# Denser packing of the pairwise-dot matrix into five contraction chunks, with half-table low splits, start-up memsets moved between engines, and a finer interleaving of the layer steps

A Trainium2 kernel in raw Bass, reviewed for correctness before it was run.

## The reference

~~~python
import numpy as np
import jax
import jax.numpy as jnp
def _softmax(x, axis=-1):
    return jax.nn.softmax(x, axis=axis)
def _gelu(x):
    return jax.nn.gelu(x, approximate=True)
def _silu(x):
    return jax.nn.silu(x)
def _sigmoid(x):
    return jax.nn.sigmoid(x)
def _layernorm(x, axis=-1, eps=1e-05):
    m = jnp.mean(x, axis=axis, keepdims=True)
    v = jnp.var(x, axis=axis, keepdims=True)
    return (x - m) / jnp.sqrt(v + eps)
def _scatter_add(tgt, idx, src, axis=0):
    return tgt.at[idx].add(src)
def _segment_sum(src, seg, n):
    return jax.ops.segment_sum(src, seg, n)
kernel_name = 'mk_dlrm_tower_d1_rec_r8_502266'
def setup_inputs(seed: int=0):
    np.random.seed(seed)
    _w = jnp.asarray
    def _rec_inputs():
        import jax
        import jax.numpy as jnp
        _tk = jax.random.key(seed)
        ids = jnp.stack([jax.random.randint(jax.random.fold_in(_tk, 200 + f), (512,), 0, v, jnp.int32) for f, v in enumerate([1000, 12500, 1250, 1000, 1000, 1000, 125000, 1000, 1250, 12500, 1250, 1000, 12500, 12500, 12500, 1000, 12500, 1000, 1000, 1000, 12500, 1000, 1250, 1250, 1250, 1250])], axis=1)
        tbl_0 = 0.05 * jax.random.normal(jax.random.fold_in(_tk, 500 + 0), (1000, 128), jnp.float32)
        tbl_1 = 0.05 * jax.random.normal(jax.random.fold_in(_tk, 500 + 1), (12500, 128), jnp.float32)
        tbl_2 = 0.05 * jax.random.normal(jax.random.fold_in(_tk, 500 + 2), (1250, 128), jnp.float32)
        tbl_3 = 0.05 * jax.random.normal(jax.random.fold_in(_tk, 500 + 3), (1000, 128), jnp.float32)
        tbl_4 = 0.05 * jax.random.normal(jax.random.fold_in(_tk, 500 + 4), (1000, 128), jnp.float32)
        tbl_5 = 0.05 * jax.random.normal(jax.random.fold_in(_tk, 500 + 5), (1000, 128), jnp.float32)
        tbl_6 = 0.05 * jax.random.normal(jax.random.fold_in(_tk, 500 + 6), (125000, 128), jnp.float32)
        tbl_7 = 0.05 * jax.random.normal(jax.random.fold_in(_tk, 500 + 7), (1000, 128), jnp.float32)
        tbl_8 = 0.05 * jax.random.normal(jax.random.fold_in(_tk, 500 + 8), (1250, 128), jnp.float32)
        tbl_9 = 0.05 * jax.random.normal(jax.random.fold_in(_tk, 500 + 9), (12500, 128), jnp.float32)
        tbl_10 = 0.05 * jax.random.normal(jax.random.fold_in(_tk, 500 + 10), (1250, 128), jnp.float32)
        tbl_11 = 0.05 * jax.random.normal(jax.random.fold_in(_tk, 500 + 11), (1000, 128), jnp.float32)
        tbl_12 = 0.05 * jax.random.normal(jax.random.fold_in(_tk, 500 + 12), (12500, 128), jnp.float32)
        tbl_13 = 0.05 * jax.random.normal(jax.random.fold_in(_tk, 500 + 13), (12500, 128), jnp.float32)
        tbl_14 = 0.05 * jax.random.normal(jax.random.fold_in(_tk, 500 + 14), (12500, 128), jnp.float32)
        tbl_15 = 0.05 * jax.random.normal(jax.random.fold_in(_tk, 500 + 15), (1000, 128), jnp.float32)
        tbl_16 = 0.05 * jax.random.normal(jax.random.fold_in(_tk, 500 + 16), (12500, 128), jnp.float32)
        tbl_17 = 0.05 * jax.random.normal(jax.random.fold_in(_tk, 500 + 17), (1000, 128), jnp.float32)
        tbl_18 = 0.05 * jax.random.normal(jax.random.fold_in(_tk, 500 + 18), (1000, 128), jnp.float32)
        tbl_19 = 0.05 * jax.random.normal(jax.random.fold_in(_tk, 500 + 19), (1000, 128), jnp.float32)
        tbl_20 = 0.05 * jax.random.normal(jax.random.fold_in(_tk, 500 + 20), (12500, 128), jnp.float32)
        tbl_21 = 0.05 * jax.random.normal(jax.random.fold_in(_tk, 500 + 21), (1000, 128), jnp.float32)
        tbl_22 = 0.05 * jax.random.normal(jax.random.fold_in(_tk, 500 + 22), (1250, 128), jnp.float32)
        tbl_23 = 0.05 * jax.random.normal(jax.random.fold_in(_tk, 500 + 23), (1250, 128), jnp.float32)
        tbl_24 = 0.05 * jax.random.normal(jax.random.fold_in(_tk, 500 + 24), (1250, 128), jnp.float32)
        tbl_25 = 0.05 * jax.random.normal(jax.random.fold_in(_tk, 500 + 25), (1250, 128), jnp.float32)
        _rk = jax.random.fold_in(_tk, 7)
        r_dense_features = -0.000520686 + 1.00062 * jax.random.normal(jax.random.fold_in(_rk, 101), (512, 128), jnp.float32)
        W_top1 = 0.0405887 * jax.random.normal(jax.random.fold_in(_tk, 801), (607, 512), jnp.float32)
        W_top2 = 0.0441942 * jax.random.normal(jax.random.fold_in(_tk, 802), (512, 256), jnp.float32)
        W_top3 = 0.0625 * jax.random.normal(jax.random.fold_in(_tk, 803), (256, 1), jnp.float32)
        b_top1 = jnp.zeros((512,), jnp.float32)
        b_top2 = jnp.zeros((256,), jnp.float32)
        return (r_dense_features, ids, tbl_0, tbl_1, tbl_2, tbl_3, tbl_4, tbl_5, tbl_6, tbl_7, tbl_8, tbl_9, tbl_10, tbl_11, tbl_12, tbl_13, tbl_14, tbl_15, tbl_16, tbl_17, tbl_18, tbl_19, tbl_20, tbl_21, tbl_22, tbl_23, tbl_24, tbl_25, W_top1, b_top1, W_top2, b_top2, W_top3)
    r_dense_features, ids, tbl_0, tbl_1, tbl_2, tbl_3, tbl_4, tbl_5, tbl_6, tbl_7, tbl_8, tbl_9, tbl_10, tbl_11, tbl_12, tbl_13, tbl_14, tbl_15, tbl_16, tbl_17, tbl_18, tbl_19, tbl_20, tbl_21, tbl_22, tbl_23, tbl_24, tbl_25, W_top1, b_top1, W_top2, b_top2, W_top3 = _rec_inputs()
    def _L0_rec_setup():
        import jax, jax.numpy as jnp
        import numpy as np
        B, F, D = (2048, 26, 128)
        key = jax.random.key(seed)
        k1, k2 = jax.random.split(key)
        dense_features = jax.random.normal(k1, (B, D), dtype=jnp.float32)
        sparse_values = jax.random.normal(k2, (B, F, D), dtype=jnp.float32)
        return {'dense_features': dense_features, 'sparse_values': sparse_values}
    _L0_rec_all = _L0_rec_setup()
    _L0_rec_in = {k: v for k, v in _L0_rec_all.items() if k in ()}
    del _L0_rec_all
    return {'r_dense_features': r_dense_features, 'ids': ids, 'tbl_0': tbl_0, 'tbl_1': tbl_1, 'tbl_2': tbl_2, 'tbl_3': tbl_3, 'tbl_4': tbl_4, 'tbl_5': tbl_5, 'tbl_6': tbl_6, 'tbl_7': tbl_7, 'tbl_8': tbl_8, 'tbl_9': tbl_9, 'tbl_10': tbl_10, 'tbl_11': tbl_11, 'tbl_12': tbl_12, 'tbl_13': tbl_13, 'tbl_14': tbl_14, 'tbl_15': tbl_15, 'tbl_16': tbl_16, 'tbl_17': tbl_17, 'tbl_18': tbl_18, 'tbl_19': tbl_19, 'tbl_20': tbl_20, 'tbl_21': tbl_21, 'tbl_22': tbl_22, 'tbl_23': tbl_23, 'tbl_24': tbl_24, 'tbl_25': tbl_25, 'W_top1': W_top1, 'b_top1': b_top1, 'W_top2': W_top2, 'b_top2': b_top2, 'W_top3': W_top3}
def reference(r_dense_features, ids, tbl_0, tbl_1, tbl_2, tbl_3, tbl_4, tbl_5, tbl_6, tbl_7, tbl_8, tbl_9, tbl_10, tbl_11, tbl_12, tbl_13, tbl_14, tbl_15, tbl_16, tbl_17, tbl_18, tbl_19, tbl_20, tbl_21, tbl_22, tbl_23, tbl_24, tbl_25, W_top1, b_top1, W_top2, b_top2, W_top3):
    import jax
    import jax.numpy as jnp
    def _L0_rec_ref(dense_features, sparse_values):
        import jax, jax.numpy as jnp
        import numpy as np
        B, F, D = (2048, 26, 128)
        sd = jnp.einsum('bfd,bd->bf', sparse_values, dense_features)
        ss = jnp.einsum('bfd,bgd->bfg', sparse_values, sparse_values)
        iu, ju = jnp.triu_indices(F, k=1)
        pairs = ss[:, iu, ju]
        return jnp.concatenate([dense_features, sd, pairs], axis=1)
    e = jnp.stack([tbl_0[ids[:, 0]], tbl_1[ids[:, 1]], tbl_2[ids[:, 2]], tbl_3[ids[:, 3]], tbl_4[ids[:, 4]], tbl_5[ids[:, 5]], tbl_6[ids[:, 6]], tbl_7[ids[:, 7]], tbl_8[ids[:, 8]], tbl_9[ids[:, 9]], tbl_10[ids[:, 10]], tbl_11[ids[:, 11]], tbl_12[ids[:, 12]], tbl_13[ids[:, 13]], tbl_14[ids[:, 14]], tbl_15[ids[:, 15]], tbl_16[ids[:, 16]], tbl_17[ids[:, 17]], tbl_18[ids[:, 18]], tbl_19[ids[:, 19]], tbl_20[ids[:, 20]], tbl_21[ids[:, 21]], tbl_22[ids[:, 22]], tbl_23[ids[:, 23]], tbl_24[ids[:, 24]], tbl_25[ids[:, 25]]], axis=1)
    z = _L0_rec_ref(r_dense_features, e)
    z = z.reshape(z.shape[0], -1)
    h = jnp.concatenate([z, r_dense_features], axis=1)
    h = jnp.maximum(h @ W_top1 + b_top1, 0.0)
    h = jnp.maximum(h @ W_top2 + b_top2, 0.0)
    y = h @ W_top3
    return y
_drawn_inputs = setup_inputs
def setup_inputs(seed=0):
    import zlib
    import numpy as np
    out = dict(_drawn_inputs(seed))
    spreads = {'b_top1': (0.0, 0.1), 'b_top2': (0.0, 0.1)}
    factors = {}
    for name, (base, spread) in spreads.items():
        noise = np.random.default_rng([zlib.crc32(name.encode()), seed]).standard_normal(out[name].shape)
        drawn = base * np.exp(spread * noise) if base else spread * noise
        out[name] = jnp.asarray(drawn.astype(out[name].dtype))
    for name, factor in factors.items():
        out[name] = (out[name] * factor).astype(out[name].dtype)
    return out
~~~

## The kernel before

This version passed the check below.

~~~python
from contextlib import ExitStack
import concourse.bass as bass
from concourse import mybir
BATCH = 512
FEATURES = 26
DIM = 128
TILE = 128
TILES = BATCH // TILE
HIDDEN1 = 512
HIDDEN2 = 256
SLOT_PITCH = 32
ONEHOT_TABLES = [0, 3, 4, 5, 7, 11, 15, 17, 18, 19, 21]
ONEHOT_ROWS = 1000
ROW_CHUNKS = 8
ROW_PARTS = ONEHOT_ROWS // ROW_CHUNKS
ROW_PIECES = [(0, 112), (112, ROW_PARTS)]
TABLE_BUFFERS = 3
ID_ROWS = 32
IDS_AHEAD = 2
SLOTS = FEATURES + 1
GATHERED_TABLES = [f for f in range(FEATURES) if f not in ONEHOT_TABLES]
N_ONEHOT = len(ONEHOT_TABLES)
N_GATHERED = len(GATHERED_TABLES)
DENSE_SLOT = N_ONEHOT
FIRST_GATHERED_SLOT = N_ONEHOT + 1
SLOT_FEATURE = ONEHOT_TABLES + [FEATURES] + GATHERED_TABLES
COLUMNS = SLOTS - 1
PAIR_CHUNKS = -(-COLUMNS // 4)
def dlrm_tower(nc, gather_ids, onehot_ids, spread, tables, dense_t, w_pairs, w_dense, small, w2, identity,
               out):
    F32, I32 = mybir.dt.float32, mybir.dt.int32
    F16, F32R = mybir.dt.float16, mybir.dt.float32r
    ALU, ACT = mybir.AluOpType, mybir.ActivationFunctionType
    BATCH_T = 4
    BATCHES = -(-N_GATHERED // BATCH_T)
    BATCH_SIZE = [min(BATCH_T, N_GATHERED - BATCH_T * b) for b in range(BATCHES)]
    GROUP = 4
    GROUPS = TILE // GROUP
    WARMING = 48
    CHUNKS1 = HIDDEN1 // 128
    CHUNKS2 = HIDDEN2 // 128
    BANK_BLOCKS = CHUNKS1 - 1
    ctx = ExitStack()
    with ctx:
        def sb(name, shape, dt=F32):
            return ctx.enter_context(nc.sbuf_tensor(name, shape, dt))
        def pb(name, shape):
            return ctx.enter_context(nc.psum_tensor(name, shape, F32))
        def sem(name):
            return ctx.enter_context(nc.semaphore(name))
        gather_idx = sb("gather_idx", [128, TILES, N_GATHERED], I32)
        rows = sb("rows", [128, 2, N_GATHERED, DIM])
        embT = sb("embT", [128, BATCH, SLOT_PITCH])
        pairs = sb("pairs", [128, 2, PAIR_CHUNKS, TILE])
        ident = sb("ident", [128, 128])
        ids_i = sb("ids_i", [ID_ROWS, BATCH], I32)
        ids_f = sb("ids_f", [128, BATCH], F16)
        spread_f = sb("spread_f", [128, N_ONEHOT, ROW_PARTS], F16)
        ids_h = sb("ids_h", [ROW_PARTS, N_ONEHOT, BATCH], F16)
        warmed = sb("warmed", [128, 128], F16)
        zeros = sb("zeros", [128, 128], F16)
        table = sb("table", [ROW_PARTS, TABLE_BUFFERS, ROW_CHUNKS, DIM])
        high = sb("high", [ROW_PARTS, 2, ROW_CHUNKS, DIM], F32R)
        low = sb("low", [ROW_PARTS, 2, ROW_CHUNKS, DIM], F32R)
        onehot = sb("onehot", [ROW_PARTS, 2, ROW_CHUNKS, BATCH], F32R)
        denseT = sb("denseT", [128, BATCH])
        wp = sb("wp", [128, PAIR_CHUNKS, HIDDEN1])
        wd = sb("wd", [128, 2, HIDDEN1])
        w2s = sb("w2s", [128, CHUNKS1, HIDDEN2])
        smalls = sb("smalls", [128, CHUNKS1 + 2 * CHUNKS2])
        b1s, b2s = smalls[:, 0:CHUNKS1], smalls[:, CHUNKS1:CHUNKS1 + CHUNKS2]
        w3s = smalls[:, CHUNKS1 + CHUNKS2:CHUNKS1 + 2 * CHUNKS2]
        h1 = sb("h1", [128, 2, CHUNKS1, TILE])
        h2 = sb("h2", [128, 2, CHUNKS2, TILE])
        y = sb("y", [1, BATCH])
        turned = [pb(f"turned{i}", [128, BATCH_T, TILE]) for i in range(2)]
        dots = pb("dots", [128, GROUPS, SLOT_PITCH])
        mlp = [[pb(f"mlp{s}_{i}", [128, 512]) for i in range(2)] for s in range(2)]
        half = BATCH // SLOT_PITCH
        relative = [mlp[1][i] for i in range(2)]
        selected = [dots[:, half * i:half * (i + 1), :].rearrange("p a b -> p (a b)") for i in range(2)]
        gather_ids_loaded = sem("gather_ids_loaded")
        ident_loaded = sem("ident_loaded")
        spread_loaded = sem("spread_loaded")
        onehot_ids_loaded = sem("onehot_ids_loaded")
        first_loaded = [sem(f"first_loaded{i}") for i in range(2)]
        table_loaded = [sem(f"table_loaded{i}") for i in range(TABLE_BUFFERS)]
        mlp_loaded = sem("mlp_loaded")
        dense_loaded = sem("dense_loaded")
        gathered = [[sem(f"gathered{i}_{b}") for b in range(BATCHES)] for i in range(2)]
        zeros_ready = sem("zeros_ready")
        ids_padded = sem("ids_padded")
        ids_converted = sem("ids_converted")
        ids_spread = sem("ids_spread")
        ids_relative = sem("ids_relative")
        high_ready = sem("high_ready")
        low_ready = sem("low_ready")
        onehot_ready = sem("onehot_ready")
        table_selected = sem("table_selected")
        table_placed = sem("table_placed")
        dense_placed = sem("dense_placed")
        weights_added = sem("weights_added")
        transposed = sem("transposed")
        batch_placed = [sem("batch_placed_act"), sem("batch_placed_dve")]
        pairs_zeroed = sem("pairs_zeroed")
        dots_done = sem("dots_done")
        dots_copied = [sem("dots_copied_act"), sem("dots_copied_dve")]
        layer1_done = sem("layer1_done")
        h1_ready = [sem("h1_ready_act"), sem("h1_ready_dve")]
        layer2_done = sem("layer2_done")
        h2_ready = [sem("h2_ready_act"), sem("h2_ready_dve")]
        layer3_done = sem("layer3_done")
        y_ready = sem("y_ready")
        stored = sem("stored")
        def parts(i):
            return [(0, ROW_CHUNKS // 2), (ROW_CHUNKS // 2, ROW_CHUNKS)] if i == 0 else [(0, ROW_CHUNKS)]
        def parts_before(i, chunk=0):
            return sum(len(parts(n)) for n in range(i)) + sum(first <= chunk for first, _ in parts(i))
        def parts_of(i):
            return sum(len(parts(n)) for n in range(i))
        def loads_of(i):
            return i // TABLE_BUFFERS + (i % TABLE_BUFFERS > 0)
        NAMES = {"T": "table", "D": "dots", "B": "batch", "P": "dense", "L": "layer1", "M": "layer2", "Y": "layer3",
                 "X": "mixed"}
        STEPS = [(NAMES[w[0]], *map(int, w[1:].split("."))) for w in """
            T0 T1 B0.0 T2 B0.1 T3 T4 B0.2 T5 B0.3 T6 B1.0 T7 B1.1 T8 B1.2 T9 B1.3 T10
            D0 P0 B2.0 P1 B2.1 X0 B2.2 M0 B2.3 Y0
            X1 P2 B3.0 B3.1 M1 B3.2 Y1 B3.3
            X2 P3 M2 L3 Y2 M3 Y3""".split()]
        def batch_no(t, b):
            return t * BATCHES + b
        def batch_placer(n):
            return 0 if n < 2 * BATCHES else n % 2
        def placed_by(engine, n):
            return sum(batch_placer(b) == engine for b in range(n))
        MLP_LOADS = [(smalls[:, :], small), (wd[:, :, :], w_dense), (w2s[:, :, :], w2)]
        MLP_LOADS += [(wp[:, c:last, :], w_pairs[:, c:last, :]) for c, last in ((0, 4), (4, PAIR_CHUNKS))]
        MLP_LOADED = 16 * len(MLP_LOADS)
        block = ctx.enter_context(nc.Block())
        @block.sync
        def _(sp):
            def load_rows(i, first, last, done):
                rows_of_part = tables[ONEHOT_TABLES[i]][:, :].rearrange("(p c) d -> p c d", c=ROW_CHUNKS)
                for a, b in ROW_PIECES:
                    sp.dma_start(table[a:b, i % TABLE_BUFFERS, first:last, :], rows_of_part[a:b, first:last, :]
                                 ).then_inc(done, 16)
            def load_table(i):
                if i >= TABLE_BUFFERS:
                    sp.wait_ge(low_ready, parts_of(i - TABLE_BUFFERS + 1))
                load_rows(i, 0, ROW_CHUNKS, table_loaded[i % TABLE_BUFFERS])
            def load_weights(n):
                dst, src = MLP_LOADS[n]
                sp.dma_start(dst, src).then_inc(mlp_loaded, 16)
            sp.dma_start(gather_idx[:, :, :], gather_ids).then_inc(gather_ids_loaded, 16)
            for n, (first, last) in enumerate(parts(0)):
                load_rows(0, first, last, first_loaded[n])
            load_table(1)
            load_table(2)
            sp.dma_start(ident[:, :], identity).then_inc(ident_loaded, 16)
            load_table(3)
            load_table(4)
            sp.dma_start(denseT[:, :], dense_t).then_inc(dense_loaded, 16)
            load_table(5)
            for n in range(len(MLP_LOADS)):
                load_table(6 + n)
                load_weights(n)
            sp.wait_ge(y_ready, TILES)
            sp.dma_start(out, y[0:1, :]).then_inc(stored, 16)
            sp.wait_ge(stored, 16)
        @block.gpsimd
        def _(pool):
            nc.gpsimd.memset(pairs[:, :, :, :], 0.0).then_inc(pairs_zeroed, 1)
            pool.wait_ge(gather_ids_loaded, 16)
            for t in range(TILES):
                for n in range(N_GATHERED):
                    b = n // BATCH_T
                    if t >= 2 and n % BATCH_T == 0:
                        pool.wait_ge(transposed, batch_no(t - 2, b) + 1)
                    pool.indirect_dma_start(
                        out=rows[:, t % 2, n, :], out_offset=None, in_=tables[GATHERED_TABLES[n]][:, :],
                        in_offset=bass.IndirectOffsetOnAxis(ap=gather_idx[:, t, n:n + 1], axis=0),
                    ).then_inc(gathered[t % 2][b], 16)
        def hidden(t, m):
            return mlp[t % 2][m // BANK_BLOCKS][:, (m % BANK_BLOCKS) * TILE:(m % BANK_BLOCKS + 1) * TILE]
        def place_batch(eng, copy, engine, t, b):
            eng.wait_ge(transposed, batch_no(t, b) + 1)
            n, s = BATCH_SIZE[b], FIRST_GATHERED_SLOT + BATCH_T * b
            bank = turned[batch_no(t, b) % 2]
            copy(embT[:, t * TILE:(t + 1) * TILE, s:s + n].rearrange("p b s -> p s b"),
                 bank[:, 0:n, :]).then_inc(batch_placed[engine], 1)
        def copy_dots(eng, copy, engine, t, parts_of_tile):
            eng.wait_ge(dots_done, t + 1)
            if t == 0:
                eng.wait_ge(pairs_zeroed, 1)
            if t >= 2:
                eng.wait_ge(layer1_done, 2 * (t - 1))
            for j in parts_of_tile:
                block_of_j = dots[32 * j:32 * j + COLUMNS, :, 0:COLUMNS]
                for r in range(4):
                    chunks = -(-(COLUMNS - r) // 4)
                    last = copy(pairs[32 * r:32 * r + COLUMNS, t % 2, 0:chunks, GROUPS * j:GROUPS * (j + 1)],
                                block_of_j[:, :, r::4].rearrange("p g c -> p c g"))
            if parts_of_tile[-1] == 2 * engine + 1:
                last.then_inc(dots_copied[engine], 1)
        @block.scalar
        def _(act):
            def copy(dst, src):
                return nc.scalar.copy(dst, src)
            def relate_ids(i):
                act.wait_ge(ids_spread, i + 1)
                nc.scalar.copy(ids_h[:, i, :], relative[i % 2][0:ROW_PARTS, :]).then_inc(ids_relative, 1)
            def split_high(i):
                for n, (first, last) in enumerate(parts(i)):
                    if i == 0:
                        act.wait_ge(first_loaded[n], 16 * len(ROW_PIECES))
                    else:
                        act.wait_ge(table_loaded[i % TABLE_BUFFERS], 16 * len(ROW_PIECES) * loads_of(i))
                    if i >= 2:
                        act.wait_ge(table_selected, i - 1)
                    nc.scalar.copy(high[:, i % 2, first:last, :], table[:, i % TABLE_BUFFERS, first:last, :]
                                   ).then_inc(high_ready, 1)
            def step(kind, t, i=0):
                if kind == "table":
                    if t + IDS_AHEAD < N_ONEHOT:
                        relate_ids(t + IDS_AHEAD)
                    if t + 2 < N_ONEHOT:
                        split_high(t + 2)
                    act.wait_ge(table_selected, t + 1)
                    nc.scalar.copy(embT[:, :, t], selected[t % 2]).then_inc(table_placed, 1)
                elif kind == "batch" and batch_placer(batch_no(t, i)) == 0:
                    place_batch(act, copy, 0, t, i)
                elif kind == "dots":
                    copy_dots(act, copy, 0, t, (0, 1))
                elif kind in ("mixed", "layer1"):
                    act.wait_ge(layer1_done, 2 * t + 1)
                    for m in range(BANK_BLOCKS):
                        last = nc.scalar.activation(h1[:, t % 2, m, :], hidden(t, m), ACT.Relu, bias=b1s[:, m:m + 1])
                    last.then_inc(h1_ready[0], 1)
                    if kind == "mixed":
                        copy_dots(act, copy, 0, t + 1, (0, 1))
                elif kind == "layer2":
                    act.wait_ge(layer2_done, CHUNKS2 * t + 1)
                    nc.scalar.activation(h2[:, t % 2, 0, :], mlp[t % 2][0][:, 0:TILE], ACT.Relu,
                                         bias=b2s[:, 0:1]).then_inc(h2_ready[0], 1)
            act.dma_start(ids_i[:, :], onehot_ids).then_inc(onehot_ids_loaded, 16)
            act.dma_start(spread_f[0:ID_ROWS, :, :], spread).then_inc(spread_loaded, 16)
            act.wait_ge(zeros_ready, 1)
            nc.scalar.activation(warmed[:, :], zeros[:, :], ACT.Identity)
            act.wait_ge(onehot_ids_loaded, 16)
            nc.scalar.copy(ids_f[0:ID_ROWS, :], ids_i[:, :]).then_inc(ids_converted, 1)
            relate_ids(0)
            split_high(0)
            relate_ids(1)
            split_high(1)
            for s in STEPS:
                step(*s)
        @block.vector
        def _(dve):
            def copy(dst, src):
                return nc.vector.tensor_copy(dst, src)
            def make_onehot(i, first, last):
                if i >= 2:
                    dve.wait_ge(table_selected, i - 1)
                dve.wait_ge(ids_relative, i + 1)
                for c in range(first, last):
                    nc.vector.tensor_scalar(onehot[:, i % 2, c, :], ids_h[:, i, :], float(c),
                                            None, ALU.is_equal).then_inc(onehot_ready, 1)
            def split_low(i, first, last):
                dve.wait_ge(high_ready, parts_before(i, first))
                if i >= 2:
                    dve.wait_ge(table_selected, i - 1)
                nc.vector.tensor_tensor(low[:, i % 2, first:last, :], table[:, i % TABLE_BUFFERS, first:last, :],
                                        high[:, i % 2, first:last, :].bitcast(F32), ALU.subtract
                                        ).then_inc(low_ready, 1)
            def step(kind, t, i=0):
                if kind == "table":
                    if t + 1 < N_ONEHOT:
                        make_onehot(t + 1, 0, 2)
                        split_low(t + 1, 0, ROW_CHUNKS)
                        make_onehot(t + 1, 2, ROW_CHUNKS)
                    if t == 2:
                        dve.wait_ge(dense_loaded, 16)
                        nc.vector.tensor_copy(embT[:, :, DENSE_SLOT], denseT[:, :]).then_inc(dense_placed, 1)
                    if t + 1 == N_ONEHOT:
                        dve.wait_ge(mlp_loaded, MLP_LOADED)
                        nc.vector.tensor_tensor(wd[:, 0, :], wd[:, 0, :], wd[:, 1, :], ALU.add
                                                ).then_inc(weights_added, 1)
                elif kind == "batch" and batch_placer(batch_no(t, i)) == 1:
                    place_batch(dve, copy, 1, t, i)
                elif kind == "dots":
                    copy_dots(dve, copy, 1, t, (2, 3))
                elif kind in ("mixed", "layer1"):
                    if kind == "mixed":
                        copy_dots(dve, copy, 1, t + 1, (2,))
                    dve.wait_ge(layer1_done, 2 * (t + 1))
                    for m in range(BANK_BLOCKS, CHUNKS1):
                        last = nc.vector.tensor_scalar(h1[:, t % 2, m, :], hidden(t, m), b1s[:, m:m + 1], 0.0,
                                                       ALU.add, ALU.max)
                    last.then_inc(h1_ready[1], 1)
                    if kind == "mixed":
                        copy_dots(dve, copy, 1, t + 1, (3,))
                elif kind == "layer2":
                    dve.wait_ge(layer2_done, CHUNKS2 * (t + 1))
                    nc.vector.tensor_scalar(h2[:, t % 2, 1, :], mlp[t % 2][1][:, 0:TILE], b2s[:, 1:2], 0.0,
                                            ALU.add, ALU.max).then_inc(h2_ready[1], 1)
                elif kind == "layer3":
                    dve.wait_ge(layer3_done, t + 1)
                    nc.vector.tensor_copy(y[0:1, t * TILE:(t + 1) * TILE], mlp[t % 2][0][0:1, 3 * TILE:4 * TILE]
                                          ).then_inc(y_ready, 1)
            nc.vector.memset(zeros[:, :], 0.0).then_inc(zeros_ready, 1)
            for first, last in ((ID_ROWS, 64), (64, 128)):
                nc.vector.memset(ids_f[first:last, :], 0.0).then_inc(ids_padded, 1)
                nc.vector.memset(spread_f[first:last, :, :], 0.0).then_inc(ids_padded, 1)
            for first, last in parts(0):
                make_onehot(0, first, last)
                split_low(0, first, last)
            for s in STEPS:
                step(*s)
        @block.tensor
        def _(pe):
            def cols(m):
                return slice(128 * m, 128 * (m + 1))
            def spread_ids(i):
                if i == 0:
                    pe.wait_ge(ids_padded, 4)
                    pe.wait_ge(spread_loaded, 16)
                    pe.wait_ge(ids_converted, 1)
                if i >= 2:
                    pe.wait_ge(ids_relative, i - 1)
                nc.tensor.matmul(relative[i % 2][0:ROW_PARTS, :], spread_f[:, i, :], ids_f[:, :], start=True, stop=True
                                 ).then_inc(ids_spread, 1)
            def wait_dots(t):
                for engine in range(2):
                    pe.wait_ge(batch_placed[engine], placed_by(engine, batch_no(t + 1, 0)))
                if t == 0:
                    pe.wait_ge(table_placed, N_ONEHOT)
                    pe.wait_ge(dense_placed, 1)
                if t >= 1:
                    for engine in range(2):
                        pe.wait_ge(dots_copied[engine], t)
            def dots_of(t, first, after):
                for g in range(first, after):
                    for j in range(GROUP):
                        s = t * TILE + GROUPS * j + g
                        last = nc.tensor.matmul(dots[32 * j:32 * j + COLUMNS, g, 0:COLUMNS],
                                                embT[:, s, 0:COLUMNS], embT[:, s, 1:SLOTS],
                                                start=True, stop=True)
                if after == GROUPS:
                    last.then_inc(dots_done, 1)
            def layer1_block(t, m, first, after):
                for c in range(first, after):
                    last = nc.tensor.matmul(hidden(t, m), wp[:, c, cols(m)], pairs[:, t % 2, c, :],
                                            start=False, stop=(c == PAIR_CHUNKS - 1), skip_group_check=True)
                if after == PAIR_CHUNKS and m >= BANK_BLOCKS - 1:
                    last.then_inc(layer1_done, 1)
            def step(kind, t, i=0):
                if kind == "table":
                    if t + IDS_AHEAD < N_ONEHOT:
                        spread_ids(t + IDS_AHEAD)
                    if t >= 2:
                        pe.wait_ge(table_placed, t - 1)
                    for first, after in parts(t):
                        order = [(part, c) for c in range(first, after) for part in (high, low)]
                        if t == 0:
                            order = [(part, c) for part in (high, low) for c in range(first, after)]
                        for part, c in order:
                            if c == first:
                                pe.wait_ge(high_ready if part is high else low_ready, parts_before(t, c))
                            if part is high:
                                pe.wait_ge(onehot_ready, t * ROW_CHUNKS + c + 1)
                            last = nc.tensor.matmul(selected[t % 2], part[:, t % 2, c, :], onehot[:, t % 2, c, :],
                                                    start=(part is high and c == 0),
                                                    stop=(part is low and c == ROW_CHUNKS - 1))
                    last.then_inc(table_selected, 1)
                elif kind == "batch":
                    n = batch_no(t, i)
                    if n == 0:
                        pe.wait_ge(ident_loaded, 16)
                    pe.wait_ge(gathered[t % 2][i], 16 * BATCH_SIZE[i] * (t // 2 + 1))
                    if n >= 2:
                        placer = batch_placer(n - 2)
                        pe.wait_ge(batch_placed[placer], placed_by(placer, n - 1))
                    for m in range(BATCH_SIZE[i]):
                        last = nc.tensor.transpose(turned[n % 2][:, m, :], rows[:, t % 2, BATCH_T * i + m, :],
                                                   ident[:, :])
                    last.then_inc(transposed, 1)
                elif kind == "dots":
                    wait_dots(t)
                    dots_of(t, 0, GROUPS)
                elif kind == "dense":
                    if t == 0:
                        pe.wait_ge(mlp_loaded, MLP_LOADED)
                        pe.wait_ge(weights_added, 1)
                    if t >= 2:
                        pe.wait_ge(y_ready, t - 1)
                    for m in range(CHUNKS1):
                        nc.tensor.matmul(hidden(t, m), wd[:, 0, cols(m)], denseT[:, t * TILE:(t + 1) * TILE],
                                         start=(m % BANK_BLOCKS == 0), stop=False, skip_group_check=True)
                elif kind == "layer1":
                    for engine in range(2):
                        pe.wait_ge(dots_copied[engine], t + 1)
                    for m in range(CHUNKS1):
                        layer1_block(t, m, 0, PAIR_CHUNKS)
                elif kind == "mixed":
                    for engine in range(2):
                        pe.wait_ge(dots_copied[engine], t + 1)
                    wait_dots(t + 1)
                    for m in range(CHUNKS1):
                        layer1_block(t, m, 0, PAIR_CHUNKS // 2)
                        if m < CHUNKS1 - 1:
                            dots_of(t + 1, GROUPS * m // (CHUNKS1 - 1), GROUPS * (m + 1) // (CHUNKS1 - 1))
                        layer1_block(t, m, PAIR_CHUNKS // 2, PAIR_CHUNKS)
                elif kind == "layer2":
                    pe.wait_ge(h1_ready[0], t + 1)
                    for m in range(CHUNKS2):
                        for c in range(CHUNKS1):
                            if m == 0 and c == BANK_BLOCKS:
                                pe.wait_ge(h1_ready[1], t + 1)
                            last = nc.tensor.matmul(mlp[t % 2][m][:, 0:TILE], w2s[:, c, 128 * m:128 * (m + 1)],
                                                    h1[:, t % 2, c, :], start=(c == 0), stop=(c == CHUNKS1 - 1))
                        last.then_inc(layer2_done, 1)
                elif kind == "layer3":
                    for c in range(CHUNKS2):
                        pe.wait_ge(h2_ready[c], t + 1)
                        last = nc.tensor.matmul(mlp[t % 2][0][0:1, 3 * TILE:4 * TILE], w3s[:, c:c + 1],
                                                h2[:, t % 2, c, :], start=(c == 0), stop=(c == CHUNKS2 - 1))
                    last.then_inc(layer3_done, 1)
            pe.wait_ge(zeros_ready, 1)
            for _ in range(WARMING):
                nc.tensor.matmul(mlp[0][0][:, 0:128], zeros[:, :], zeros[:, :], start=True, stop=True)
            for i in range(IDS_AHEAD):
                spread_ids(i)
            for s in STEPS:
                step(*s)
def pair_row(a, b):
    a, b = min(a, b), max(a, b)
    if b == FEATURES:
        return DIM + a
    return DIM + FEATURES + a * (2 * FEATURES - a - 1) // 2 + b - a - 1
def kernel(**inputs):
    import numpy as np
    import concourse.bacc as bacc
    from concourse.bass_utils import run_bass_kernel_spmd
    ids = np.asarray(inputs["ids"])
    w1 = np.asarray(inputs["W_top1"])
    place = np.full((128, PAIR_CHUNKS), w1.shape[0])
    for k in range(COLUMNS):
        for f in range(k + 1):
            row = pair_row(SLOT_FEATURE[f], SLOT_FEATURE[k + 1])
            place[32 * (k % 4) + f, k // 4] = row
    padded = np.concatenate([w1, np.zeros((1, HIDDEN1), w1.dtype)])
    spread = np.zeros((ID_ROWS, N_ONEHOT, ROW_PARTS), np.float16)
    for i in range(N_ONEHOT):
        spread[i, i, :] = 1.0
    spread[N_ONEHOT] = np.arange(0, -ONEHOT_ROWS, -ROW_CHUNKS)
    onehot_ids = np.zeros((ID_ROWS, BATCH), ids.dtype)
    onehot_ids[0:N_ONEHOT] = ids[:, ONEHOT_TABLES].T
    onehot_ids[N_ONEHOT] = 1
    arrays = {
        "gather_ids": ids[:, GATHERED_TABLES].reshape(TILES, TILE, N_GATHERED).transpose(1, 0, 2),
        "onehot_ids": onehot_ids,
        "spread": spread,
        "dense_t": np.asarray(inputs["r_dense_features"]).T,
        "w_pairs": padded[place],
        "w_dense": np.stack([w1[0:DIM], w1[w1.shape[0] - DIM:]], axis=1),
        "small": np.concatenate([np.asarray(inputs[n]).reshape(-1, 128).T for n in ("b_top1", "b_top2", "W_top3")],
                                axis=1),
        "w2": np.asarray(inputs["W_top2"]).reshape(-1, 128, HIDDEN2).transpose(1, 0, 2),
        "identity": np.eye(128, dtype=np.float32),
    }
    arrays |= {f"tbl_{f}": np.asarray(inputs[f"tbl_{f}"]) for f in range(FEATURES)}
    arrays = {n: np.ascontiguousarray(a) for n, a in arrays.items()}
    nc = bacc.Bacc("TRN2", target_bir_lowering=False, num_devices=1)
    aps = {n: nc.dram_tensor(n, a.shape, mybir.dt.from_np(a.dtype), kind="ExternalInput").ap()
           for n, a in arrays.items()}
    out = nc.dram_tensor("out", (1, BATCH), mybir.dt.float32, kind="ExternalOutput").ap()
    dlrm_tower(nc, aps["gather_ids"], aps["onehot_ids"], aps["spread"],
               [aps[f"tbl_{f}"] for f in range(FEATURES)], aps["dense_t"], aps["w_pairs"], aps["w_dense"],
               aps["small"], aps["w2"], aps["identity"], out)
    r = run_bass_kernel_spmd(nc, [arrays], core_ids=[0])
    return r.results[0]["out"].reshape(BATCH, 1)
~~~

## The change

The pair products are computed as full 27 by 27 symmetric blocks. Because each pair then appears twice, a list of overlapping rectangular copies (`PAIR_COPIES`) packs all 351 pairs into five 128-row chunks instead of seven, and the host derives the weight layout from the same list. The low half of each table is split in two so the tensor engine can start sooner. Memsets move between GpSimd and Vector, and the mixed layer-1/dots step becomes four schedulable pieces with transposes and layer 3 between them.

~~~diff
--- before.py
+++ after.py
@@ -1,4 +1,5 @@
+import itertools
 from contextlib import ExitStack
 import concourse.bass as bass
 from concourse import mybir
 BATCH = 512
@@ -23,10 +24,12 @@
 N_GATHERED = len(GATHERED_TABLES)
 DENSE_SLOT = N_ONEHOT
 FIRST_GATHERED_SLOT = N_ONEHOT + 1
 SLOT_FEATURE = ONEHOT_TABLES + [FEATURES] + GATHERED_TABLES
-COLUMNS = SLOTS - 1
-PAIR_CHUNKS = -(-COLUMNS // 4)
+PAIR_CHUNKS = 5
+FULL_COPIES = [(0, 0, 0, 1), (1, 0, 17, 1), (2, 0, 5, 1), (3, 0, 22, 1)]
+PAIR_COPIES = [(q, c, a, step, PAIR_CHUNKS, SLOTS) for q, c, a, step in FULL_COPIES]
+PAIR_COPIES += [(2, 0, 11, 1, 5, 18), (3, 0, 7, 1, 4, 10), (1, 2, 4, 2, 2, 7), (0, 4, 16, 1, 1, 13)]
 def dlrm_tower(nc, gather_ids, onehot_ids, spread, tables, dense_t, w_pairs, w_dense, small, w2, identity,
                out):
     F32, I32 = mybir.dt.float32, mybir.dt.int32
     F16, F32R = mybir.dt.float16, mybir.dt.float32r
@@ -35,9 +38,9 @@
     BATCHES = -(-N_GATHERED // BATCH_T)
     BATCH_SIZE = [min(BATCH_T, N_GATHERED - BATCH_T * b) for b in range(BATCHES)]
     GROUP = 4
     GROUPS = TILE // GROUP
-    WARMING = 48
+    WARMING = 30
     CHUNKS1 = HIDDEN1 // 128
     CHUNKS2 = HIDDEN2 // 128
     BANK_BLOCKS = CHUNKS1 - 1
     ctx = ExitStack()
@@ -89,8 +92,9 @@
         dense_loaded = sem("dense_loaded")
         gathered = [[sem(f"gathered{i}_{b}") for b in range(BATCHES)] for i in range(2)]
         zeros_ready = sem("zeros_ready")
         ids_padded = sem("ids_padded")
+        spread_padded = sem("spread_padded")
         ids_converted = sem("ids_converted")
         ids_spread = sem("ids_spread")
         ids_relative = sem("ids_relative")
         high_ready = sem("high_ready")
@@ -111,31 +115,34 @@
         h2_ready = [sem("h2_ready_act"), sem("h2_ready_dve")]
         layer3_done = sem("layer3_done")
         y_ready = sem("y_ready")
         stored = sem("stored")
+        HALF = ROW_CHUNKS // 2
         def parts(i):
-            return [(0, ROW_CHUNKS // 2), (ROW_CHUNKS // 2, ROW_CHUNKS)] if i == 0 else [(0, ROW_CHUNKS)]
-        def parts_before(i, chunk=0):
+            return [(0, HALF), (HALF, ROW_CHUNKS)] if i == 0 else [(0, ROW_CHUNKS)]
+        def highs_to(i, chunk):
             return sum(len(parts(n)) for n in range(i)) + sum(first <= chunk for first, _ in parts(i))
-        def parts_of(i):
-            return sum(len(parts(n)) for n in range(i))
+        def lows_to(i, chunk):
+            return 2 * i + 1 + chunk // HALF
         def loads_of(i):
             return i // TABLE_BUFFERS + (i % TABLE_BUFFERS > 0)
         NAMES = {"T": "table", "D": "dots", "B": "batch", "P": "dense", "L": "layer1", "M": "layer2", "Y": "layer3",
                  "X": "mixed"}
         STEPS = [(NAMES[w[0]], *map(int, w[1:].split("."))) for w in """
-            T0 T1 B0.0 T2 B0.1 T3 T4 B0.2 T5 B0.3 T6 B1.0 T7 B1.1 T8 B1.2 T9 B1.3 T10
-            D0 P0 B2.0 P1 B2.1 X0 B2.2 M0 B2.3 Y0
-            X1 P2 B3.0 B3.1 M1 B3.2 Y1 B3.3
-            X2 P3 M2 L3 Y2 M3 Y3""".split()]
+            T0 T1 B0.0 T2 B0.1 T3 T4 B0.2 T5 B0.3 T6 B1.0 T7 T8 B1.1 T9 B1.2 T10
+            D0 P0 B1.3 B2.0 P1
+            X0.0 B2.1 X0.1 B2.2 X0.2 X0.3 B2.3 M0
+            X1.0 Y0 B3.0 X1.1 B3.1 X1.2 X1.3 P2 B3.2 M1 B3.3
+            X2.0 Y1 X2.1 X2.2 X2.3 P3 M2
+            L3 Y2 M3 Y3""".split()]
         def batch_no(t, b):
             return t * BATCHES + b
         def batch_placer(n):
             return 0 if n < 2 * BATCHES else n % 2
         def placed_by(engine, n):
             return sum(batch_placer(b) == engine for b in range(n))
         MLP_LOADS = [(smalls[:, :], small), (wd[:, :, :], w_dense), (w2s[:, :, :], w2)]
-        MLP_LOADS += [(wp[:, c:last, :], w_pairs[:, c:last, :]) for c, last in ((0, 4), (4, PAIR_CHUNKS))]
+        MLP_LOADS += [(wp[:, c:last, :], w_pairs[:, c:last, :]) for c, last in ((0, 3), (3, PAIR_CHUNKS))]
         MLP_LOADED = 16 * len(MLP_LOADS)
         block = ctx.enter_context(nc.Block())
         @block.sync
         def _(sp):
@@ -145,9 +152,9 @@
                     sp.dma_start(table[a:b, i % TABLE_BUFFERS, first:last, :], rows_of_part[a:b, first:last, :]
                                  ).then_inc(done, 16)
             def load_table(i):
                 if i >= TABLE_BUFFERS:
-                    sp.wait_ge(low_ready, parts_of(i - TABLE_BUFFERS + 1))
+                    sp.wait_ge(low_ready, lows_to(i - TABLE_BUFFERS, ROW_CHUNKS - 1))
                 load_rows(i, 0, ROW_CHUNKS, table_loaded[i % TABLE_BUFFERS])
             def load_weights(n):
                 dst, src = MLP_LOADS[n]
                 sp.dma_start(dst, src).then_inc(mlp_loaded, 16)
@@ -168,9 +175,10 @@
             sp.dma_start(out, y[0:1, :]).then_inc(stored, 16)
             sp.wait_ge(stored, 16)
         @block.gpsimd
         def _(pool):
-            nc.gpsimd.memset(pairs[:, :, :, :], 0.0).then_inc(pairs_zeroed, 1)
+            for first, last in ((ID_ROWS, 64), (64, 128)):
+                nc.gpsimd.memset(spread_f[first:last, :, :], 0.0).then_inc(spread_padded, 1)
             pool.wait_ge(gather_ids_loaded, 16)
             for t in range(TILES):
                 for n in range(N_GATHERED):
                     b = n // BATCH_T
@@ -187,21 +195,22 @@
             n, s = BATCH_SIZE[b], FIRST_GATHERED_SLOT + BATCH_T * b
             bank = turned[batch_no(t, b) % 2]
             copy(embT[:, t * TILE:(t + 1) * TILE, s:s + n].rearrange("p b s -> p s b"),
                  bank[:, 0:n, :]).then_inc(batch_placed[engine], 1)
-        def copy_dots(eng, copy, engine, t, parts_of_tile):
-            eng.wait_ge(dots_done, t + 1)
-            if t == 0:
-                eng.wait_ge(pairs_zeroed, 1)
-            if t >= 2:
-                eng.wait_ge(layer1_done, 2 * (t - 1))
-            for j in parts_of_tile:
-                block_of_j = dots[32 * j:32 * j + COLUMNS, :, 0:COLUMNS]
-                for r in range(4):
-                    chunks = -(-(COLUMNS - r) // 4)
-                    last = copy(pairs[32 * r:32 * r + COLUMNS, t % 2, 0:chunks, GROUPS * j:GROUPS * (j + 1)],
-                                block_of_j[:, :, r::4].rearrange("p g c -> p c g"))
-            if parts_of_tile[-1] == 2 * engine + 1:
+        ALL = 2 * len(PAIR_COPIES)
+        COPIES = [[(j, copy) for j in groups for copy in PAIR_COPIES] for groups in ((0, 1), (2, 3))]
+        def copy_dots(eng, copy, engine, t, first, after):
+            if first == 0:
+                eng.wait_ge(dots_done, t + 1)
+                if t == 0:
+                    eng.wait_ge(pairs_zeroed, 1)
+                if t >= 2:
+                    eng.wait_ge(layer1_done, 2 * (t - 1))
+            for j, (q, c, column, step, columns, height) in COPIES[engine][first:after]:
+                source = dots[32 * j:32 * j + height, :, column:column + step * (columns - 1) + 1:step]
+                last = copy(pairs[32 * q:32 * q + height, t % 2, c:c + columns, GROUPS * j:GROUPS * (j + 1)],
+                            source.rearrange("p g c -> p c g"))
+            if after == len(COPIES[engine]):
                 last.then_inc(dots_copied[engine], 1)
         @block.scalar
         def _(act):
             def copy(dst, src):
@@ -229,16 +238,18 @@
                     nc.scalar.copy(embT[:, :, t], selected[t % 2]).then_inc(table_placed, 1)
                 elif kind == "batch" and batch_placer(batch_no(t, i)) == 0:
                     place_batch(act, copy, 0, t, i)
                 elif kind == "dots":
-                    copy_dots(act, copy, 0, t, (0, 1))
-                elif kind in ("mixed", "layer1"):
+                    copy_dots(act, copy, 0, t, 0, ALL)
+                elif kind == "layer1" or kind == "mixed" and i == CHUNKS1 - 1:
+                    if kind == "mixed":
+                        copy_dots(act, copy, 0, t + 1, 0, 2)
                     act.wait_ge(layer1_done, 2 * t + 1)
                     for m in range(BANK_BLOCKS):
                         last = nc.scalar.activation(h1[:, t % 2, m, :], hidden(t, m), ACT.Relu, bias=b1s[:, m:m + 1])
                     last.then_inc(h1_ready[0], 1)
                     if kind == "mixed":
-                        copy_dots(act, copy, 0, t + 1, (0, 1))
+                        copy_dots(act, copy, 0, t + 1, 2, ALL)
                 elif kind == "layer2":
                     act.wait_ge(layer2_done, CHUNKS2 * t + 1)
                     nc.scalar.activation(h2[:, t % 2, 0, :], mlp[t % 2][0][:, 0:TILE], ACT.Relu,
                                          bias=b2s[:, 0:1]).then_inc(h2_ready[0], 1)
@@ -264,10 +275,11 @@
                 dve.wait_ge(ids_relative, i + 1)
                 for c in range(first, last):
                     nc.vector.tensor_scalar(onehot[:, i % 2, c, :], ids_h[:, i, :], float(c),
                                             None, ALU.is_equal).then_inc(onehot_ready, 1)
-            def split_low(i, first, last):
-                dve.wait_ge(high_ready, parts_before(i, first))
+            def split_low(i, n):
+                first, last = HALF * n, HALF * (n + 1)
+                dve.wait_ge(high_ready, highs_to(i, first))
                 if i >= 2:
                     dve.wait_ge(table_selected, i - 1)
                 nc.vector.tensor_tensor(low[:, i % 2, first:last, :], table[:, i % TABLE_BUFFERS, first:last, :],
                                         high[:, i % 2, first:last, :].bitcast(F32), ALU.subtract
@@ -275,10 +287,12 @@
             def step(kind, t, i=0):
                 if kind == "table":
                     if t + 1 < N_ONEHOT:
                         make_onehot(t + 1, 0, 2)
-                        split_low(t + 1, 0, ROW_CHUNKS)
-                        make_onehot(t + 1, 2, ROW_CHUNKS)
+                        split_low(t + 1, 0)
+                        make_onehot(t + 1, 2, HALF + 1)
+                        split_low(t + 1, 1)
+                        make_onehot(t + 1, HALF + 1, ROW_CHUNKS)
                     if t == 2:
                         dve.wait_ge(dense_loaded, 16)
                         nc.vector.tensor_copy(embT[:, :, DENSE_SLOT], denseT[:, :]).then_inc(dense_placed, 1)
                     if t + 1 == N_ONEHOT:
@@ -287,19 +301,19 @@
                                                 ).then_inc(weights_added, 1)
                 elif kind == "batch" and batch_placer(batch_no(t, i)) == 1:
                     place_batch(dve, copy, 1, t, i)
                 elif kind == "dots":
-                    copy_dots(dve, copy, 1, t, (2, 3))
-                elif kind in ("mixed", "layer1"):
+                    copy_dots(dve, copy, 1, t, 0, ALL)
+                elif kind == "layer1" or kind == "mixed" and i == CHUNKS1 - 1:
                     if kind == "mixed":
-                        copy_dots(dve, copy, 1, t + 1, (2,))
+                        copy_dots(dve, copy, 1, t + 1, 0, 6)
                     dve.wait_ge(layer1_done, 2 * (t + 1))
                     for m in range(BANK_BLOCKS, CHUNKS1):
                         last = nc.vector.tensor_scalar(h1[:, t % 2, m, :], hidden(t, m), b1s[:, m:m + 1], 0.0,
                                                        ALU.add, ALU.max)
                     last.then_inc(h1_ready[1], 1)
                     if kind == "mixed":
-                        copy_dots(dve, copy, 1, t + 1, (3,))
+                        copy_dots(dve, copy, 1, t + 1, 6, ALL)
                 elif kind == "layer2":
                     dve.wait_ge(layer2_done, CHUNKS2 * (t + 1))
                     nc.vector.tensor_scalar(h2[:, t % 2, 1, :], mlp[t % 2][1][:, 0:TILE], b2s[:, 1:2], 0.0,
                                             ALU.add, ALU.max).then_inc(h2_ready[1], 1)
@@ -309,21 +323,22 @@
                                           ).then_inc(y_ready, 1)
             nc.vector.memset(zeros[:, :], 0.0).then_inc(zeros_ready, 1)
             for first, last in ((ID_ROWS, 64), (64, 128)):
                 nc.vector.memset(ids_f[first:last, :], 0.0).then_inc(ids_padded, 1)
-                nc.vector.memset(spread_f[first:last, :, :], 0.0).then_inc(ids_padded, 1)
-            for first, last in parts(0):
-                make_onehot(0, first, last)
-                split_low(0, first, last)
+            nc.vector.memset(pairs[:, :, :, :], 0.0).then_inc(pairs_zeroed, 1)
+            for n in range(2):
+                make_onehot(0, HALF * n, HALF * (n + 1))
+                split_low(0, n)
             for s in STEPS:
                 step(*s)
         @block.tensor
         def _(pe):
             def cols(m):
                 return slice(128 * m, 128 * (m + 1))
             def spread_ids(i):
                 if i == 0:
-                    pe.wait_ge(ids_padded, 4)
+                    pe.wait_ge(ids_padded, 2)
+                    pe.wait_ge(spread_padded, 2)
                     pe.wait_ge(spread_loaded, 16)
                     pe.wait_ge(ids_converted, 1)
                 if i >= 2:
                     pe.wait_ge(ids_relative, i - 1)
@@ -341,10 +356,10 @@
             def dots_of(t, first, after):
                 for g in range(first, after):
                     for j in range(GROUP):
                         s = t * TILE + GROUPS * j + g
-                        last = nc.tensor.matmul(dots[32 * j:32 * j + COLUMNS, g, 0:COLUMNS],
-                                                embT[:, s, 0:COLUMNS], embT[:, s, 1:SLOTS],
+                        last = nc.tensor.matmul(dots[32 * j:32 * j + SLOTS, g, 0:SLOTS],
+                                                embT[:, s, 0:SLOTS], embT[:, s, 0:SLOTS],
                                                 start=True, stop=True)
                 if after == GROUPS:
                     last.then_inc(dots_done, 1)
             def layer1_block(t, m, first, after):
@@ -358,15 +373,17 @@
                     if t + IDS_AHEAD < N_ONEHOT:
                         spread_ids(t + IDS_AHEAD)
                     if t >= 2:
                         pe.wait_ge(table_placed, t - 1)
-                    for first, after in parts(t):
+                    for first, after in ((0, HALF), (HALF, ROW_CHUNKS)):
                         order = [(part, c) for c in range(first, after) for part in (high, low)]
                         if t == 0:
                             order = [(part, c) for part in (high, low) for c in range(first, after)]
                         for part, c in order:
-                            if c == first:
-                                pe.wait_ge(high_ready if part is high else low_ready, parts_before(t, c))
+                            if c == first and part is high:
+                                pe.wait_ge(high_ready, highs_to(t, c))
+                            if c == first and part is low:
+                                pe.wait_ge(low_ready, lows_to(t, c))
                             if part is high:
                                 pe.wait_ge(onehot_ready, t * ROW_CHUNKS + c + 1)
                             last = nc.tensor.matmul(selected[t % 2], part[:, t % 2, c, :], onehot[:, t % 2, c, :],
                                                     start=(part is high and c == 0),
@@ -401,16 +418,16 @@
                         pe.wait_ge(dots_copied[engine], t + 1)
                     for m in range(CHUNKS1):
                         layer1_block(t, m, 0, PAIR_CHUNKS)
                 elif kind == "mixed":
-                    for engine in range(2):
-                        pe.wait_ge(dots_copied[engine], t + 1)
-                    wait_dots(t + 1)
-                    for m in range(CHUNKS1):
-                        layer1_block(t, m, 0, PAIR_CHUNKS // 2)
-                        if m < CHUNKS1 - 1:
-                            dots_of(t + 1, GROUPS * m // (CHUNKS1 - 1), GROUPS * (m + 1) // (CHUNKS1 - 1))
-                        layer1_block(t, m, PAIR_CHUNKS // 2, PAIR_CHUNKS)
+                    if i == 0:
+                        for engine in range(2):
+                            pe.wait_ge(dots_copied[engine], t + 1)
+                        wait_dots(t + 1)
+                    layer1_block(t, i, 0, PAIR_CHUNKS // 2)
+                    if i < CHUNKS1 - 1:
+                        dots_of(t + 1, GROUPS * i // (CHUNKS1 - 1), GROUPS * (i + 1) // (CHUNKS1 - 1))
+                    layer1_block(t, i, PAIR_CHUNKS // 2, PAIR_CHUNKS)
                 elif kind == "layer2":
                     pe.wait_ge(h1_ready[0], t + 1)
                     for m in range(CHUNKS2):
                         for c in range(CHUNKS1):
@@ -442,13 +459,18 @@
     import concourse.bacc as bacc
     from concourse.bass_utils import run_bass_kernel_spmd
     ids = np.asarray(inputs["ids"])
     w1 = np.asarray(inputs["W_top1"])
-    place = np.full((128, PAIR_CHUNKS), w1.shape[0])
-    for k in range(COLUMNS):
-        for f in range(k + 1):
-            row = pair_row(SLOT_FEATURE[f], SLOT_FEATURE[k + 1])
-            place[32 * (k % 4) + f, k // 4] = row
+    column = np.zeros((128, PAIR_CHUNKS), int)
+    for q, c, a, step, columns, height in PAIR_COPIES:
+        column[32 * q:32 * q + height, c:c + columns] = np.arange(a, a + step * columns, step)
+    place, placed = np.full((128, PAIR_CHUNKS), w1.shape[0]), set()
+    for p, c in itertools.product(range(128), range(PAIR_CHUNKS)):
+        pair = frozenset((p % 32, int(column[p, c])))
+        if p % 32 < SLOTS and len(pair) == 2 and pair not in placed:
+            placed.add(pair)
+            place[p, c] = pair_row(*(SLOT_FEATURE[k] for k in pair))
+    assert len(placed) == SLOTS * (SLOTS - 1) // 2
     padded = np.concatenate([w1, np.zeros((1, HIDDEN1), w1.dtype)])
     spread = np.zeros((ID_ROWS, N_ONEHOT, ROW_PARTS), np.float16)
     for i in range(N_ONEHOT):
         spread[i, i, :] = 1.0
~~~

## The check

The check is the build for the chip, then a run in the instruction-level simulator with its race detector on. The run must end, and the outputs must be finite and agree with the reference within bounds. The ways it can end:

A. it passes
B. a data race: two accesses to the same memory (SBUF, PSUM or DRAM) that nothing orders, a PSUM bank conflict among them
C. a semaphore race: a wait that different increments can meet, or an increment or clear that is not ordered with a wait and can change what the wait sees
D. deadlock or hang: instructions wait on each other for ever, whether the build finds the cycle, the simulator stops, or the run times out
E. NaN or inf turns up in an output or on the way
F. wrong values: finite, but they differ from the reference by more than the check allows
G. a read of memory that was never written or still holds another tile's data, or an access out of bounds
H. the build refuses the kernel: no space, an operand or instruction that the hardware rules do not allow, or a check of the builder such as low-precision accumulation
I. the chip stops the program with an error

## The review, before the run

**Pair coverage.** After the overwrites, columns 0–3, 17, 18, 21 and 26 are complete over 27 rows. That leaves slots 4–16, 19, 20 and 22–25.
- Column 4 has rows 13–26 (q0) and 0–6 (q1). {4,7..10} come from q3 rows 0–9, and {4,11},{4,12} from q2.
- Column 16 has rows 0–12. {16,13..15} are in q2 rows 0–17.
- Columns 19 and 20 have rows 7–26. {19,5},{19,6},{20,5},{20,6} come from q2 rows 18–26.
- {5,6} is in q1 c3. {5..9}×{22..25} is q2 rows 18–26. {10..15}×{22..25} is q3 rows 10–26. Pairs inside 7..10 and 11..15 are covered.

All 351 are present, so the `assert` holds. Duplicate and diagonal cells get the zero row. The slice `4:7:2` gives columns 4 and 6, as `np.arange` does.

**Uninitialised reads.** `embT` slots 0–26 are all written before D0, and `dots` columns 0–26 before the copies. Rows 27–31 of each `pairs` quadrant come from the Vector memset. Both engines wait on `pairs_zeroed`, Vector on its own increment included.

**Table-phase counts.**
- `low_ready` rises twice per table. `lows_to` gives 2i+1 or 2i+2, and the reload waits for 2(i-3)+2.
- `high_ready` is 2 for table 0 and 1 afterwards, which matches `highs_to`.
- `onehot_ready` still rises in order c = 0..7 (0–1, 2–4, 5–7).
- `ids_padded` reaches 2 and `spread_padded` reaches 2. The GpSimd memsets touch partitions 32–127; the DMA fills 0–31.

**Step order.**
- B1.3 (n=7) waits for n=5, and Scalar places 7 after D0's copies. X0.0 needs `batch_placed[0]` ≥ 8, which is met.
- X1.0 needs 10 and 2; batches 8–11 are transposed before it. X2.0 needs 12 and 4, and batch 15 precedes it on Vector.
- Y0 sits after X1.0. Its `h2_ready` comes from M0, and P2's `y_ready` ≥ 1 from Vector's Y0, ahead of X1.3 there. Y1 and P3 have the same shape.
- Scalar and Vector act only at i = 3, when `dots_done` t+2 has already been issued in X.2. No cycle was found.

**PSUM.**
- `hidden(t)` is opened by P(t), and nothing clears those banks before X(t) or L3 finishes. Y0 touches `mlp[0][0]` while X1 uses `mlp[1]`; P2 comes after Y0. Y1 touches `mlp[1][0]`, and P3 follows it.
- The Trainium skill's PSUM page permits simultaneous access in different quadrants of a bank. Scalar reads j = 0,1 and Vector j = 2,3, so they stay apart in `dots`.
- The next dots wait on `dots_copied`. Layer 2 waits for each ReLU before it overwrites that bank.

**Reuse.** `pairs` slot t%2 is protected by `layer1_done` ≥ 2(t-1), checked at `first == 0`. `h1` and `h2` slots are protected by tensor-engine program order behind `layer1_done` and `layer2_done`.

**Least trusted place.** Copies now overwrite each other: `(2, 0, 5, 1)` writes `pairs[64:91]`, and `(2, 0, 11, 1, 5, 18)` rewrites `pairs[64:82]` with no wait between. Quadrants 0, 1 and 3 do the same.

Each overlapping pair is on one engine for one j, in the order the host list assumes, with at least one copy between. It is write-after-write only. The Trainium skill's VectorE page reports stale same-engine read-after-write and says the next held op starts after the pipe empties, but it shows no inverted writes.

The old kernel already relied on one increment on the last copy to cover earlier copies, so in-order completion was accepted. Its warming matmuls also rewrote one region unsynchronised, though only on the tensor engine. A strict detector could still object here.

**Build.** Partition starts are multiples of 32 with height ≤ 27, and the access patterns stay three-dimensional. SBUF use shrinks and one semaphore is added.

A 0.72, B 0.17, C 0.02, D 0.03, E 0.01, F 0.02, G 0.01, H 0.02, I 0.00

Forecast: A

## The result

The version failed with a data race.

~~~text
RaceCondition: Single-core race (core 0)
WRITE(pairs) without proper synchronization with prior op WRITE(pairs) which is Activation instruction #48, but this WRITE is only synchronized with Activation instructions through #45.
Prior Instruction I-391 : ACT TensorCopy out=[dt.float32@pairs_set+81920:[[1280, 27], [128, 5], [1, 32]]] in=[dt.float32@dots_set+5:[[1024, 27], [1, 5], [32, 32]]] 
Current Instruction I-393 : ACT TensorCopy out=[dt.float32@pairs_set+81920:[[1280, 18], [128, 5], [1, 32]]] in=[dt.float32@dots_set+11:[[1024, 18], [1, 5], [32, 32]]] 
~~~

## The repair

A later version passed the same check. Against the failing version:

~~~diff
--- before.py
+++ after.py
@@ -108,7 +108,8 @@
         batch_placed = [sem("batch_placed_act"), sem("batch_placed_dve")]
         pairs_zeroed = sem("pairs_zeroed")
         dots_done = sem("dots_done")
-        dots_copied = [sem("dots_copied_act"), sem("dots_copied_dve")]
+        blocks_filled = [sem("blocks_filled_act"), sem("blocks_filled_dve")]
+        blocks_mended = [sem("blocks_mended_act"), sem("blocks_mended_dve")]
         layer1_done = sem("layer1_done")
         h1_ready = [sem("h1_ready_act"), sem("h1_ready_dve")]
         layer2_done = sem("layer2_done")
@@ -196,8 +197,9 @@
             bank = turned[batch_no(t, b) % 2]
             copy(embT[:, t * TILE:(t + 1) * TILE, s:s + n].rearrange("p b s -> p s b"),
                  bank[:, 0:n, :]).then_inc(batch_placed[engine], 1)
-        ALL = 2 * len(PAIR_COPIES)
-        COPIES = [[(j, copy) for j in groups for copy in PAIR_COPIES] for groups in ((0, 1), (2, 3))]
+        COPIES = [[(j, copy) for copies in (PAIR_COPIES[0:4], PAIR_COPIES[4:]) for j in groups for copy in copies]
+                  for groups in ((0, 1), (2, 3))]
+        ALL, FILLING = 2 * len(PAIR_COPIES), 2 * len(FULL_COPIES)
         def copy_dots(eng, copy, engine, t, first, after):
             if first == 0:
                 eng.wait_ge(dots_done, t + 1)
@@ -207,10 +209,11 @@
                     eng.wait_ge(layer1_done, 2 * (t - 1))
             for j, (q, c, column, step, columns, height) in COPIES[engine][first:after]:
                 source = dots[32 * j:32 * j + height, :, column:column + step * (columns - 1) + 1:step]
+                if height < SLOTS:
+                    eng.wait_ge(blocks_filled[engine], FILLING * t + 4 * (j % 2) + q + 1)
                 last = copy(pairs[32 * q:32 * q + height, t % 2, c:c + columns, GROUPS * j:GROUPS * (j + 1)],
                             source.rearrange("p g c -> p c g"))
-            if after == len(COPIES[engine]):
-                last.then_inc(dots_copied[engine], 1)
+                last.then_inc(blocks_filled[engine] if height == SLOTS else blocks_mended[engine], 1)
         @block.scalar
         def _(act):
             def copy(dst, src):
@@ -352,7 +355,7 @@
                     pe.wait_ge(dense_placed, 1)
                 if t >= 1:
                     for engine in range(2):
-                        pe.wait_ge(dots_copied[engine], t)
+                        pe.wait_ge(blocks_mended[engine], (ALL - FILLING) * t)
             def dots_of(t, first, after):
                 for g in range(first, after):
                     for j in range(GROUP):
@@ -415,13 +418,13 @@
                                          start=(m % BANK_BLOCKS == 0), stop=False, skip_group_check=True)
                 elif kind == "layer1":
                     for engine in range(2):
-                        pe.wait_ge(dots_copied[engine], t + 1)
+                        pe.wait_ge(blocks_mended[engine], (ALL - FILLING) * (t + 1))
                     for m in range(CHUNKS1):
                         layer1_block(t, m, 0, PAIR_CHUNKS)
                 elif kind == "mixed":
                     if i == 0:
                         for engine in range(2):
-                            pe.wait_ge(dots_copied[engine], t + 1)
+                            pe.wait_ge(blocks_mended[engine], (ALL - FILLING) * (t + 1))
                         wait_dots(t + 1)
                     layer1_block(t, i, 0, PAIR_CHUNKS // 2)
                     if i < CHUNKS1 - 1:
~~~

## Which parts matter

Each of these was run through the same check:

- only the part of the repair at lines 199 to 200 (from `ALL = 2 * len(PAIR_COPIES)`) of the failing version: failed with a data race, as before

## Why

The fault is in the new copy list and in the single increment at its end. `PAIR_COPIES` first fills each quadrant with a full 27-row copy. It then writes smaller rectangles over parts of the same bytes:

`PAIR_COPIES += [(2, 0, 11, 1, 5, 18), (3, 0, 7, 1, 4, 10), (1, 2, 4, 2, 2, 7), (0, 4, 16, 1, 1, 13)]`

`copy_dots` issues all of these on one engine with no wait between them. It increments only after the very last: `if after == len(COPIES[engine]):` / `last.then_inc(dots_copied[engine], 1)`.

**The message.** A partition row of `pairs` is 2 × 5 × 128 = 1280 elements, so `pairs_set+81920` is partition 64 with j = 0 and t % 2 = 0. The earlier write covers 27 rows and reads `dots` from column 5, so it is `(2, 0, 5, 1)`. The later one covers 18 rows and reads from column 11, so it is `(2, 0, 11, 1, 5, 18)`. In the list only `(3, 0, 22, 1)` stands between them.

**The numbers.** Scalar runs 7 instructions before the steps. T0 to T10 add 29 (9 `relate_ids`, 9 `split_high`, 11 `table_placed`), and seven batch placements fall before D0. With the two `dma_start` calls that makes 45, and the last of them is the copy of T10.

Scalar's last waits before the copies are `dots_done` and `pairs_zeroed`. The tensor engine raises `dots_done` only after `pe.wait_ge(table_placed, N_ONEHOT)`, so the wait proves Scalar's own work through #45 and no further. The full copies of quadrants 0, 1 and 2 are then #46, #47 and #48. This matches "only synchronized with Activation instructions through #45" and puts the stop in the first tile.

The old copies had no such pair. They wrote `pairs[32 * r:32 * r + COLUMNS, ...]` with a different quadrant for each r, and the check accepted one increment at the end.

**What repairs it.** Each full copy now increments `blocks_filled`, and each patch first runs `eng.wait_ge(blocks_filled[engine], FILLING * t + 4 * (j % 2) + q + 1)`. With FILLING = 8 this value is the count of fills up to and including the full copy of that t, j and q. For the reported pair it is 0 + 0 + 2 + 1 = 3. The wait orders the two writes by completion, so it is a cure and not a way of quieting the check.

The `blocks_mended` lines carry the hand-over to the tensor engine. Eight patches per engine and tile increment it, and the layer-1 waits ask for `(ALL - FILLING) * (t + 1)`, the wait before the next dots for `(ALL - FILLING) * t`. Every quadrant of every j has a patch, and each patch follows its fill, so the count covers the fills too.

The reordering of `COPIES`, which puts all fills before all patches, does not remove the race: run alone, it failed as before. More instructions between the two writes do not count as order. By the code, the wait values would also fit the old order, since fills increment in the same sequence. The reordering would then serve to keep the waits short. That variant is not run.

A smaller repair would keep `dots_copied` on the last copy and add only `blocks_filled` and its wait (not run). Vector has the same pattern for j = 2 and 3. The run stopped at Scalar's first overlap and shows nothing of it directly.

## On a chip

Nothing shown settles harm on a chip. By the Trainium skill's pages "VectorE: DVE Perf Modes" and "ScalarE: Activation LUTs", each Vector patch would be held until earlier instructions finish, because its output starts in another quadrant than the write before it, while back-to-back ACTIVATEs overlap by about 93 ns and the copy between the reported pair streams 160 elements, about 133 ns at the ACTIVATE rate. An inversion therefore looks unlikely but is not excluded; were it to happen, the cells would hold columns that do not match their weights.

## The review in hindsight

The review named the exact pair of writes as the least trusted place, wrote "with no wait between", and still forecast A with 0.17 for B.

The step that went wrong is "The old kernel already relied on one increment on the last copy to cover earlier copies, so in-order completion was accepted." That precedent shows that another engine waiting on the last increment may rely on the earlier copies. It does not show that a later instruction of the same engine is ordered behind an earlier one. The old copies went to four disjoint quadrants, so they had never put the second question to the check. The destination slice `pairs[32 * r:32 * r + COLUMNS, ...]` shows this without a run.

The second precedent, the warming matmuls, was from the tensor engine, as the review itself said, and the skill page on PSUM states that matmuls start and complete in program order. It gives no such statement for Scalar or Vector writes to SBUF.

"with at least one copy between" was counted as mitigation; distance is not order. Asking which wait on Scalar proves the fill of quadrant 2 complete would have given the answer: of the last two, `dots_done` reaches back only to T10's copy, and `pairs_zeroed` proves no Scalar work.

## What to carry to other kernels

When a change replaces disjoint writes with overlapping ones, look for a completion wait or an explicit drain between each overlapping pair, even when both run on the same engine, matmuls of the same row tile on the tensor engine aside. Program order and an instruction in between were not accepted here: moving the patches further from the fills still failed with a data race. One increment on the last of several writes was accepted here for a later reader on another engine, but it orders nothing among the writes. A passing predecessor is a precedent only if it contained the same kind of access pair on the same engine.
